# A change to a kernel

A Trainium2 kernel in raw Bass. Each change is traced through the code before it is run; then its result is given, and at the end why.

## The inputs

From the reference program:

~~~python
kernel_name = 'mk_decoder_postln_d1_seqx_r8_a3af19'
~~~

The reference program's inputs, by name, type and shape:

~~~text
x: float32 [128, 64, 128]
ctx_1024: float32 [128, 64, 128]
L0_attn_W_attn: float32 [128, 384]
L0_attn_W_proj: float32 [128, 128]
L0_xattn_WQ: float32 [128, 1024]
L0_xattn_WK: float32 [128, 1024]
L0_xattn_WV: float32 [128, 1024]
L0_xattn_WO: float32 [1024, 128]
L0_xattn_bO: float32 [128]
L0_ffn_router_w: float32 [16, 128]
L0_ffn_router_b: float32 [16]
L0_ffn_expert_w: float32 [16, 128, 128]
~~~

## The kernel

This version passes the check below.

~~~python
from contextlib import ExitStack
import concourse.bass as bass
from concourse import mybir
P = 128
ALU = mybir.AluOpType
ACT = mybir.ActivationFunctionType
AX = mybir.AxisListType
F32 = mybir.dt.float32
F32R = mybir.dt.float32r
C = 128
T = 64
B = 128
H = 16
J = H // 2
E = 16
TOP = 6
NB = 4
NR = NB // 2
TOK = NB * T
NT = B // NB
HD = C // H
DK = 64
LN_EPS = 1e-5
TOP_EPS = 1e-10
GATE_STEPS = 22
ADD_STEPS = 10
K_IDENT = 0
K_CAUSAL = K_IDENT + P
K_QMASK = K_CAUSAL + T
K_KMASK = K_QMASK + J
K_COLS = K_KMASK + 2
JOBS = [
    ("Q", "G0", "l1"), ("K", "G1", "l1"), ("V", "M1", "l1"), ("X1T", "M0", "l2"), ("S2_0", "S", "l2"),
    ("VB0", "G0", "l1"), ("VB1", "G1", "l1"), ("S1_0", "T0", "l1"), ("VB2", "G0", "l1"), ("VB3", "G1", "l1"),
    ("S1_1", "T1", "l1"), ("S2_1", "S", "l2"),
    ("Z0", "G0", "l1"), ("Z1", "G1", "l1"), ("S1_2", "T0", "l1"), ("Z2", "G0", "l1"), ("Z3", "G1", "l1"),
    ("FF0", "G0", "ff"), ("Z4", "G1", "l1"), ("S1_3", "T1", "l1"), ("Z5", "G0", "l1"), ("FF1", "G1", "ff"),
    ("Z6", "G0", "l1"), ("PT0a", "T0", "l2"), ("FF2", "G1", "ff"), ("PT0b", "T1", "l2"), ("Z7", "G0", "l1"),
    ("FF3", "G1", "ff"), ("AC0", "", "l2"),
    ("PT1a", "T0", "l2"), ("PT1b", "T1", "l2"), ("VB4", "G0", "l1"), ("FF4", "G1", "ff"), ("AC1", "M1", "l2"),
    ("FF5", "G0", "ff"), ("VB5", "G1", "l1"), ("FF6", "G0", "ff"), ("Y", "M0", "l1"), ("VB6", "G1", "l1"),
    ("X2T", "M1", "l2"), ("FF7", "G0", "ff"), ("PR", "M0", "l1"), ("VB7", "G1", "l1"), ("LG", "M1", "l2"),
]
BANK = {job: bank for job, bank, _ in JOBS}
BANKS = ["G0", "G1", "S", "T0", "T1", "M0", "M1"]
def stages(turn):
    return {s for s, t in (("l1", turn + 1), ("l2", turn), ("ff", turn - 1), ("out", turn - 2)) if 0 <= t < NT}
def fills(bank, on, before=None):
    n = 0
    for job, b, stage in JOBS:
        if job == before:
            break
        n += b == bank and stage in on
    return n
ALL = {"l1", "l2", "ff", "out"}
def earlier(turn, job):
    bank = BANK[job]
    first = fills(bank, stages(-1)) + fills(bank, stages(0))
    if isinstance(turn, int) and not 1 <= turn <= NT - 2:
        n = sum(fills(bank, stages(u)) for u in range(-1, turn))
        return n + fills(bank, stages(turn), job)
    return (turn - 1) * fills(bank, ALL) + (first + fills(bank, ALL, job))
def decoder(nc, x, x_t, ctx_t, w_attn, w_proj, wq_t, wk_t, wv_t, wo, b_o, router_t, router_b, expert_w, consts, out):
    ctx = ExitStack()
    with ctx:
        def sb(name, shape, dt=F32):
            return ctx.enter_context(nc.sbuf_tensor(name, shape, dt))
        def sem(name):
            return ctx.enter_context(nc.semaphore(name))
        ps = {}
        for b in BANKS:
            ps[b] = ctx.enter_context(nc.psum_tensor("ps_" + b, [P, 1024 if b == "S" else 512], F32))
        full = {b: sem("full_" + b) for b in BANKS}
        emptied = {b: sem("emptied_" + b) for b in BANKS}
        const = sb("const", [P, K_COLS])
        ident = const[:, K_IDENT:K_IDENT + P]
        causal = const[:, K_CAUSAL:K_CAUSAL + T]
        qmask = const[:, K_QMASK:K_QMASK + J]
        kmask = const[:, K_KMASK:K_KMASK + 2]
        w_attn_sb = sb("w_attn_sb", [P, 3 * C])
        w_proj_sb = sb("w_proj_sb", [P, 2, C])
        w_qk_hi, w_qk_lo = sb("w_qk_hi", [P, 2 * C], F32R), sb("w_qk_lo", [P, 2 * C], F32R)
        bo_sb = sb("bo_sb", [P, C])
        rb_sb = sb("rb_sb", [P, E])
        router_sb = sb("router_sb", [P, E])
        a_hi, a_lo = sb("a_hi", [P, H, C], F32R), sb("a_lo", [P, H, C], F32R)
        vo_hi, vo_lo = sb("vo_hi", [P, 2, J * C], F32R), sb("vo_lo", [P, 2, J * C], F32R)
        ex_hi, ex_lo = sb("ex_hi", [P, E * C], F32R), sb("ex_lo", [P, E * C], F32R)
        x_sb = sb("x_sb", [P, NR, C])
        xT = sb("xT", [P, NB, 2, T])
        cT = sb("cT", [P, TOK])
        xT_hi, xT_lo = sb("xT_hi", [P, TOK], F32R), sb("xT_lo", [P, TOK], F32R)
        cT_hi, cT_lo = sb("cT_hi", [P, TOK], F32R), sb("cT_lo", [P, TOK], F32R)
        qm = sb("qm", [P, NB, J, T])
        kp = sb("kp", [P, NB, 2, T])
        vp = sb("vp", [P, NB, J, 32])
        relu = sb("relu", [P, 2, J * T])
        allowed = sb("allowed", [P, J * T])
        poly = sb("poly", [P, J * T])
        p1 = sb("p1", [P, NB, J * T])
        yT = sb("yT", [P, 2, TOK])
        r1 = sb("r1", [P, NR, C])
        x1 = sb("x1", [P, NR, C])
        x1b = sb("x1b", [P, NR, C])
        x1T = sb("x1T", [P, TOK])
        z = sb("z", [P, NB, H, T])
        p2 = sb("p2", [P, NR, H * T])
        p2T = sb("p2T", [P, NR, J, P])
        vb_raw = sb("vb_raw", [P, NR, 2, J * C])
        vb = sb("vb", [P, NB, J * C])
        r2 = sb("r2", [P, NR, C])
        x2 = sb("x2", [P, NR, C])
        x2T = sb("x2T", [P, TOK])
        x2T_hi, x2T_lo = sb("x2T_hi", [P, TOK], F32R), sb("x2T_lo", [P, TOK], F32R)
        weighted = sb("weighted", [P, NR, E * C])
        base3, r3 = sb("base3", [P, NR, C]), sb("r3", [P, NR, C])
        x3 = sb("x3", [P, NR, C])
        rowmax, rowsum, rowinv = sb("rowmax", [P, NR, H]), sb("rowsum", [P, NR, H]), sb("rowinv", [P, NR, H])
        stats, mv, rstd = sb("stats", [P, 3, NR, 6]), sb("mv", [P, 3, NR, 2]), sb("rstd", [P, 3, NR])
        power, one, scratch = sb("power", [P, NR]), sb("one", [P, 1]), sb("scratch", [P, 1])
        logit = sb("logit", [P, NR, E])
        lmax, lsum, linv = sb("lmax", [P, NR]), sb("lsum", [P, NR]), sb("linv", [P, NR])
        prob, left = sb("prob", [P, NR, E + 2]), sb("left", [P, NR, E + 2])
        best = sb("best", [P, NR, 8])
        gate = sb("gate", [P, NR, E])
        tsum, tinv = sb("tsum", [P, NR]), sb("tinv", [P, NR])
        gsum, ginv, geps = sb("gsum", [P, NR]), sb("ginv", [P, NR]), sb("geps", [P, NR])
        wq_ld, wk_ld = weighted[:, 0, 0:J * C], weighted[:, 0, J * C:2 * J * C]
        wv_ld, wo_ld = weighted[:, 1, 0:J * C], weighted[:, 1, J * C:2 * J * C]
        ex_ld = z[:].rearrange("p b h t -> p (b h t)")[:, 0:E * C]
        w_in, expert_in = sem("w_in"), sem("expert_in")
        zeroed, power_set = sem("zeroed"), sem("power_set")
        product_ready, product_hi, product_read = sem("product_ready"), sem("product_hi"), sem("product_read")
        weights_hi, weights_split = sem("weights_hi"), sem("weights_split")
        x_in, xT_in, cT_in = sem("x_in"), sem("xT_in"), sem("cT_in")
        xT_hi_ready, xT_split = sem("xT_hi_ready"), sem("xT_split")
        cT_hi_ready, cT_split = sem("cT_hi_ready"), sem("cT_split")
        relu_ready, square_ready, allowed_ready, p1_ready = sem("relu_ready"), sem("square_ready"), sem("allowed_ready"), sem("p1_ready")
        x1_ready, x1b_ready = sem("x1_ready"), sem("x1b_ready")
        vb_in = sem("vb_in")
        rowmax_ready, exp_ready, rowsum_ready, rowinv_ready, p2_ready = sem("rowmax_ready"), sem("exp_ready"), sem("rowsum_ready"), sem("rowinv_ready"), sem("p2_ready")
        x2_ready, x2T_hi_ready, x2T_split = sem("x2_ready"), sem("x2T_hi_ready"), sem("x2T_split")
        logit_exp_ready, gate_steps = sem("logit_exp_ready"), sem("gate_steps")
        weighted_ready, add_steps = sem("weighted_ready"), sem("add_steps")
        x3_ready, out_done = sem("x3_ready"), sem("out_done")
        ln_stats, ln_var, ln_eps, ln_rstd = ([sem(f"ln{n}_{what}") for n in (1, 2, 3)] for what in ("stats", "var", "eps", "rstd"))
        N_SETUP = 2 * H // 4
        def wait(eng, s, n):
            if not (isinstance(n, int) and n == 0):
                eng.wait_ge(s, n)
        def wait_full(eng, turn, job):
            wait(eng, full[BANK[job]], earlier(turn, job) + 1)
        def wait_emptied(eng, turn, job):
            wait(eng, emptied[BANK[job]], earlier(turn, job) + 1)
        def turns(eng, body):
            for i in range(-1, 3):
                body(i)
            with eng.Fori(3, NT - 2) as i:
                body(i)
            for i in range(NT - 2, NT + 2):
                body(i)
        def product_hi_part(n):
            what, par, q = n // 4, n % 2, n // 2 % 2
            src = ps[("G0", "G1")[par]][:].rearrange("p (j c) -> p j c", j=4)
            if what == 0:
                return a_hi[:].rearrange("p (j e) c -> p e j c", e=2)[:, par, 4 * q:4 * q + 4], src, float(DK) ** -0.5
            return vo_hi[:, par, 512 * q:512 * q + 512].rearrange("p (j c) -> p j c", j=4), src, 1.0
        def product_lo_part(n):
            what, par, q = n // 4, n % 2, n // 2 % 2
            if what == 0:
                return a_lo[:].rearrange("p (j e) c -> p e j c", e=2)[:, par, 4 * q:4 * q + 4]
            return vo_lo[:, par, 512 * q:512 * q + 512].rearrange("p (j c) -> p j c", j=4)
        def on(turn):
            return stages(turn) if isinstance(turn, int) else ALL
        tile_x = x.rearrange("(t r h) s c -> t (h s) r c", r=NR, h=2)
        tile_out = out.rearrange("(t r h) s c -> t (h s) r c", r=NR, h=2)
        def at(ap, t):
            return ap[bass.ds(t, 1)][0]
        block = ctx.enter_context(nc.Block())
        @block.sync
        def _(sp):
            for dst, src in ((const[:], consts), (w_attn_sb[:], w_attn), (wq_ld, wq_t), (wk_ld, wk_t), (wv_ld, wv_t),
                             (wo_ld.rearrange("p (j c) -> p j c", j=J), wo.rearrange("(j p) c -> p j c", p=P)),
                             (router_sb[:], router_t),
                             (bo_sb[:], b_o.partition_broadcast(P)), (rb_sb[:], router_b.partition_broadcast(P))):
                sp.dma_start(dst, src).then_inc(w_in, 16)
            sp.wait_ge(zeroed, 1)
            for g in range(4):
                sp.dma_start(w_proj_sb[32 * g:32 * g + 16], w_proj.rearrange("(a g c) n -> g c a n", a=2, g=4)[g]).then_inc(w_in, 16)
            sp.dma_start(ex_ld.rearrange("p (e n) -> p e n", e=E), expert_w.rearrange("e p n -> p e n")).then_inc(expert_in, 16)
            def load(t):
                sp.dma_start(cT[:], at(ctx_t, t)).then_inc(cT_in, 16)
                sp.dma_start(xT[:], at(x_t, t)).then_inc(xT_in, 16)
            def load_x(t):
                sp.dma_start(x_sb[:], at(tile_x, t)).then_inc(x_in, 16)
            load(0)
            load_x(0)
            def body(i):
                t = i + 1
                more = not isinstance(i, int) or t + 1 < NT
                if "l1" in on(i) and more:
                    sp.wait_ge(cT_split, t + 1)
                    sp.wait_ge(xT_split, t + 1)
                    wait_full(sp, i, "V")
                    load(t + 1)
                if "out" in on(i):
                    sp.wait_ge(x3_ready, NR * (i - 1))
                    sp.dma_start(at(tile_out, i - 2), x3[:]).then_inc(out_done, 16)
                def place(r):
                    for half in range(2):
                        for par in range(2):
                            sp.dma_start(vb[64 * par:64 * par + 64, 2 * r + half], vb_raw[64 * half:64 * half + 64, r, par]).then_inc(vb_in, 16)
                if "l1" in on(i):
                    if "l2" in on(i):
                        wait_full(sp, i, "AC1")
                    wait_emptied(sp, i, "VB3")
                    place(0)
                    if more:
                        wait_emptied(sp, i, "PR")
                        load_x(t + 1)
                    wait_emptied(sp, i, "VB7")
                    place(1)
            turns(sp, body)
            sp.wait_ge(out_done, 16 * NT)
        @block.tensor
        def _(pe):
            def mm(o, l, r, start=True, stop=True):
                return pe.matmul(o, l, r, start=start, stop=stop)
            def mm3(o, l_hi, l_lo, r_hi, r_lo):
                mm(o, l_hi, r_hi, True, False)
                mm(o, l_hi, r_lo, False, False)
                return mm(o, l_lo, r_hi, False, True)
            pe.wait_ge(w_in, 16 * 13)
            for n in range(N_SETUP):
                what, par, q = n // 4, n % 2, n // 2 % 2
                rows = slice(64 * par, 64 * par + 64)
                left_w, right_w = ((wk_ld, wq_ld), (wv_ld, wo_ld))[what]
                if n >= 2:
                    pe.wait_ge(product_read, n - 1)
                for k in range(4):
                    j = 4 * q + k
                    cols = slice(C * j, C * j + C)
                    last = mm(ps[("G0", "G1")[par]][:, C * k:C * k + C], left_w[rows, cols], right_w[rows, cols])
                last.then_inc(product_ready, 1)
            pe.wait_ge(product_read, N_SETUP)
            pe.wait_ge(weights_split, 2)
            def body(i):
                t = i + 1
                tf = i - 1
                def q():
                    pe.wait_ge(xT_split, t + 1)
                    return mm3(ps["G0"][:, 0:TOK], w_qk_hi[:, 0:C], w_qk_lo[:, 0:C], xT_hi[:], xT_lo[:])
                def k():
                    return mm3(ps["G1"][:, 0:TOK], w_qk_hi[:, C:2 * C], w_qk_lo[:, C:2 * C], xT_hi[:], xT_lo[:])
                def v():
                    pe.wait_ge(xT_in, 16 * (t + 1))
                    for b in range(NB):
                        last = mm(ps["M1"][:, C * b:C * b + C], xT[:, b].rearrange("p a t -> p (a t)"), w_attn_sb[:, 2 * C:3 * C])
                    return last
                def s1(b):
                    wait_emptied(pe, i, "Q")
                    wait_emptied(pe, i, "K")
                    return mm(ps[("T0", "T1")[b % 2]][:], kp[:, b].rearrange("p a t -> p (a t)"), qm[:, b].rearrange("p j t -> p (j t)"))
                def y():
                    wait_emptied(pe, i, "V")
                    pe.wait_ge(p1_ready, NB * (t + 1))
                    out_y = ps["M0"][:].rearrange("p (a n) -> p a n", a=2)
                    for b in range(NB):
                        for j in range(J):
                            a, g = j // 4, j % 4
                            last = mm(out_y[32 * g:32 * g + 32, a, T * b:T * b + T], vp[:, b, j], p1[:, b, T * j:T * j + T])
                    return last
                def pr():
                    wait_emptied(pe, i, "Y")
                    for r in range(NR):
                        for a in range(2):
                            last = mm(ps["M0"][:, C * r:C * r + C], yT[:, a, P * r:P * r + P], w_proj_sb[:, a], a == 0, a == 1)
                    return last
                def x1_turn():
                    pe.wait_ge(x1_ready, NR * (i + 1))
                    for r in range(NR):
                        last = pe.transpose(ps["M0"][:, P * r:P * r + P], x1[:, r], ident)
                    return last
                def z_heads(n):
                    for k in range(2):
                        last = mm3(ps[BANK[f"Z{n}"]][:, TOK * k:TOK * k + TOK], a_hi[:, 2 * n + k], a_lo[:, 2 * n + k], cT_hi[:], cT_lo[:])
                    return last
                def vb_part(n):
                    pe.wait_ge(cT_split, t + 1)
                    r, par, q = n // 4, n // 2 % 2, n % 2
                    cols, rows = slice(512 * q, 512 * q + 512), slice(P * r, P * r + P)
                    return mm3(ps[BANK[f"VB{n}"]][:], cT_hi[:, rows], cT_lo[:, rows], vo_hi[:, par, cols], vo_lo[:, par, cols])
                def s2(r):
                    wait_emptied(pe, i, "X1T")
                    wait_emptied(pe, i - 1, "Z7")
                    for q in range(2):
                        for h in range(2):
                            b = 2 * r + h
                            last = mm(ps["S"][64 * h:64 * h + 64, 512 * q:512 * q + 512], x1T[:, T * b:T * b + T],
                                      z[:, b, 8 * q:8 * q + 8].rearrange("p h t -> p (h t)"))
                    return last
                def p2_turn(r, q):
                    pe.wait_ge(p2_ready, NR * i + r + 1)
                    for k in range(4):
                        j = 4 * q + k
                        last = pe.transpose(ps[("T0", "T1")[q]][:, P * k:P * k + P], p2[:, r, P * j:P * j + P], ident)
                    return last
                def ac(r):
                    pe.wait_ge(vb_in, 128 * (i + 1))
                    wait_emptied(pe, i, f"PT{r}b")
                    for j in range(J):
                        for h in range(2):
                            last = mm(ps["M1"][64 * h:64 * h + 64, C * r:C * r + C], p2T[:, r, j, T * h:T * h + T],
                                      vb[:, 2 * r + h, C * j:C * j + C], j == 0, j == J - 1)
                    return last
                def x2_turn():
                    pe.wait_ge(x2_ready, NR * (i + 1))
                    for r in range(NR):
                        last = pe.transpose(ps["M1"][:, P * r:P * r + P], x2[:, r], ident)
                    return last
                def lg():
                    wait_emptied(pe, i, "X2T")
                    for r in range(NR):
                        last = mm(ps["M1"][:, E * r:E * r + E], x2T[:, P * r:P * r + P], router_sb[:])
                    return last
                def ff(n):
                    pe.wait_ge(x2T_split, tf + 1)
                    r, q = n // 4, n % 4
                    rows, cols = slice(P * r, P * r + P), slice(512 * q, 512 * q + 512)
                    return mm3(ps[BANK[f"FF{n}"]][:], x2T_hi[:, rows], x2T_lo[:, rows], ex_hi[:, cols], ex_lo[:, cols])
                work = {"Q": q, "K": k, "V": v, "Y": y, "PR": pr, "X1T": x1_turn, "X2T": x2_turn, "LG": lg,
                        "S2_0": lambda: s2(0), "S2_1": lambda: s2(1), "AC0": lambda: ac(0), "AC1": lambda: ac(1),
                        "PT0a": lambda: p2_turn(0, 0), "PT0b": lambda: p2_turn(0, 1),
                        "PT1a": lambda: p2_turn(1, 0), "PT1b": lambda: p2_turn(1, 1)}
                for job, bank, stage in JOBS:
                    if stage not in on(i):
                        continue
                    if job == "AC0":
                        wait(pe, emptied["M1"], earlier(i, "AC1"))
                    elif job != "AC1":
                        wait(pe, emptied[bank], earlier(i, job))
                    if job in work:
                        last = work[job]()
                    elif job[0] == "Z":
                        last = z_heads(int(job[1:]))
                    elif job[:2] == "VB":
                        last = vb_part(int(job[2:]))
                    elif job[:2] == "S1":
                        last = s1(int(job[3:]))
                    else:
                        last = ff(int(job[2:]))
                    if bank:
                        last.then_inc(full[bank], 1)
            turns(pe, body)
        @block.scalar
        def _(act):
            def copy(dst, src, scale=1.0):
                return nc.scalar.activation(dst, src, ACT.Copy, scale=scale)
            act.wait_ge(w_in, 16 * 13)
            copy(w_qk_hi[:], w_attn_sb[:, 0:2 * C]).then_inc(weights_hi, 1)
            for n in range(N_SETUP):
                act.wait_ge(product_ready, n + 1)
                copy(*product_hi_part(n)).then_inc(product_hi, 1)
            act.wait_ge(expert_in, 16)
            copy(ex_hi[:], ex_ld).then_inc(weights_hi, 1)
            def body(i):
                t, f = i + 1, i - 1
                def exp(r):
                    wait_emptied(act, i, f"S2_{r}")
                    nc.scalar.activation(p2[:, r], p2[:, r], ACT.Exp).then_inc(exp_ready, 1)
                def relu_square(b):
                    wait_full(act, i, f"S1_{b}")
                    nc.scalar.activation(relu[:, b % 2], ps[BANK[f"S1_{b}"]][:], ACT.Relu).then_inc(relu_ready, 1)
                    act.wait_ge(relu_ready, NB * t + b + 1)
                    nc.scalar.activation(relu[:, b % 2], relu[:, b % 2], ACT.Square).then_inc(square_ready, 1)
                def move(job, dst, src, scale=1.0):
                    wait_full(act, i, job)
                    copy(dst, src, scale).then_inc(emptied[BANK[job]], 1)
                def move_z(n):
                    bank = ps[BANK[f"Z{n}"]][:].rearrange("p (h b t) -> p h b t", h=2, b=NB)
                    move(f"Z{n}", z[:, :, 2 * n:2 * n + 2].rearrange("p b h t -> p h b t"), bank)
                def move_p2T(r, q):
                    job = f"PT{r}" + "ab"[q]
                    move(job, p2T[:, r, 4 * q:4 * q + 4].rearrange("p j n -> p (j n)"), ps[BANK[job]][:])
                def move_vb(n):
                    if n == 0:
                        wait(act, vb_in, 128 * t)
                    r, par, q = n // 4, n // 2 % 2, n % 2
                    move(f"VB{n}", vb_raw[:, r, par, 512 * q:512 * q + 512], ps[BANK[f"VB{n}"]][:])
                def move_keys():
                    wait_full(act, i, "K")
                    keys = ps["G1"][:, 0:TOK].rearrange("p (b t) -> p b t", b=NB)
                    copy(kp[:, :, 0], keys, kmask[:, 0:1])
                    copy(kp[:, :, 1], keys, kmask[:, 1:2]).then_inc(emptied["G1"], 1)
                def move_values():
                    wait_full(act, i, "V")
                    values = ps["M1"][:].rearrange("p (b j c) -> p b j c", b=NB, j=J)
                    copy(vp[0:64, :, :, 0:HD], values[0:64, :, :, 0:HD])
                    copy(vp[64:128, :, :, HD:2 * HD], values[64:128, :, :, HD:2 * HD]).then_inc(emptied["M1"], 1)
                def logit_exp():
                    act.wait_ge(gate_steps, GATE_STEPS * i + 2)
                    nc.scalar.activation(logit[:], logit[:], ACT.Exp).then_inc(logit_exp_ready, 1)
                steps = [
                    ("l1", move_keys), ("l1", move_values), ("l2", lambda: move("X1T", x1T[:], ps["M0"][:, 0:TOK])),
                    ("l1", lambda: move_vb(0)), ("l1", lambda: move_vb(1)), ("l2", lambda: exp(0)),
                    ("l1", lambda: relu_square(0)), ("l1", lambda: move_vb(2)), ("l1", lambda: move_vb(3)),
                    ("l1", lambda: relu_square(1)), ("l1", lambda: move_z(0)), ("l1", lambda: move_z(1)),
                    ("l1", lambda: relu_square(2)), ("l1", lambda: move_z(2)), ("l2", lambda: exp(1)),
                    ("l1", lambda: move_z(3)), ("l1", lambda: move_z(4)), ("l1", lambda: relu_square(3)),
                    ("l1", lambda: move_z(5)), ("l1", lambda: move_z(6)),
                    ("l2", lambda: move_p2T(0, 0)), ("l2", lambda: move_p2T(0, 1)), ("l1", lambda: move_z(7)),
                    ("l2", lambda: move_p2T(1, 0)), ("l2", lambda: move_p2T(1, 1)), ("l1", lambda: move_vb(4)),
                    ("l1", lambda: move_vb(5)), ("l1", lambda: move("Y", yT[:].rearrange("p a n -> p (a n)"), ps["M0"][:], 1e-3)),
                    ("l1", lambda: move_vb(6)), ("l2", lambda: move("X2T", x2T[:], ps["M1"][:, 0:TOK])), ("l1", lambda: move_vb(7)),
                    ("l2", logit_exp),
                ]
                for stage, step in steps:
                    if stage in on(i):
                        step()
            turns(act, body)
        @block.vector
        def _(dve):
            V = nc.vector
            V.memset(w_proj_sb[:], 0.0).then_inc(zeroed, 1)
            V.memset(vp[:], 0.0)
            V.memset(prob[:], -1.0).then_inc(zeroed, 1)
            dve.wait_ge(zeroed, 2)
            dve.wait_ge(w_in, 16 * 13)
            dve.wait_ge(weights_hi, 1)
            V.tensor_tensor(w_qk_lo[:], w_attn_sb[:, 0:2 * C], w_qk_hi[:].bitcast(F32), ALU.subtract).then_inc(weights_split, 1)
            for n in range(N_SETUP):
                dve.wait_ge(product_hi, n + 1)
                hi, src, scale = product_hi_part(n)
                V.scalar_tensor_tensor(product_lo_part(n), src, scale, hi.bitcast(F32), ALU.mult, ALU.subtract).then_inc(product_read, 1)
            dve.wait_ge(weights_hi, 2)
            V.tensor_tensor(ex_lo[:], ex_ld, ex_hi[:].bitcast(F32), ALU.subtract).then_inc(weights_split, 1)
            def body(i):
                t, f = i + 1, i - 1
                def hold_wait():
                    V.memset(scratch[:], 0.0)
                def norm_stats(n, src):
                    for r in range(NR):
                        V.bn_stats(stats[:, n - 1, r], src[:, r]).then_inc(ln_stats[n - 1], 1)
                def norm_var(n, tile):
                    dve.wait_ge(ln_stats[n - 1], NR * (tile + 1))
                    hold_wait()
                    for r in range(NR):
                        V.bn_aggr(mv[:, n - 1, r], stats[:, n - 1, r]).then_inc(ln_var[n - 1], 1)
                    dve.wait_ge(ln_var[n - 1], NR * (tile + 1))
                    V.tensor_scalar(rstd[:, n - 1], mv[:, n - 1, :, 1], LN_EPS, None, ALU.add).then_inc(ln_eps[n - 1], 1)
                def norm_apply(n, tile, src, dst, done):
                    dve.wait_ge(ln_rstd[n - 1], tile + 1)
                    for r in range(NR):
                        V.tensor_scalar(dst[:, r], src[:, r], mv[:, n - 1, r, 0:1], rstd[:, n - 1, r:r + 1], ALU.subtract, ALU.mult).then_inc(done, 1)
                def row_max(r):
                    wait_full(dve, i, f"S2_{r}")
                    scores = ps["S"][:].rearrange("p (h k) -> p h k", h=H)
                    V.tensor_reduce(rowmax[:, r], scores, AX.X, ALU.max).then_inc(rowmax_ready, 1)
                    dve.wait_ge(rowmax_ready, NR * i + r + 1)
                    V.tensor_tensor(p2[:, r].rearrange("p (h k) -> p h k", h=H), scores,
                                    rowmax[:, r].unsqueeze(2).broadcast_to([P, H, T]), ALU.subtract).then_inc(emptied["S"], 1)
                def row_sum(r):
                    dve.wait_ge(exp_ready, NR * i + r + 1)
                    V.tensor_reduce(rowsum[:, r], p2[:, r].rearrange("p (h k) -> p h k", h=H), AX.X, ALU.add).then_inc(rowsum_ready, 1)
                    dve.wait_ge(rowsum_ready, NR * i + r + 1)
                    V.reciprocal(rowinv[:, r], rowsum[:, r]).then_inc(rowinv_ready, 1)
                def polymax(b):
                    bank, name = ps[BANK[f"S1_{b}"]][:], BANK[f"S1_{b}"]
                    wait(dve, p1_ready, NB * t + b)
                    dve.wait_ge(relu_ready, NB * t + b + 1)
                    V.scalar_tensor_tensor(allowed[:].rearrange("p (j n) -> p j n", j=J), bank.rearrange("p (j n) -> p j n", j=J), -100.0,
                                           causal.unsqueeze(1).broadcast_to([P, J, T]), ALU.is_ge, ALU.mult).then_inc(allowed_ready, 1)
                    dve.wait_ge(square_ready, NB * t + b + 1)
                    V.scalar_tensor_tensor(poly[:], bank, -0.01, relu[:, b % 2], ALU.mult, ALU.max).then_inc(emptied[name], 1)
                    dve.wait_ge(allowed_ready, NB * t + b + 1)
                    wait_emptied(dve, i, f"S1_{b}")
                    V.scalar_tensor_tensor(p1[:, b], poly[:], 1.0, allowed[:], ALU.add, ALU.mult).then_inc(p1_ready, 1)
                def weigh(n):
                    r, q = n // 4, n % 4
                    job = f"FF{n}"
                    wait_full(dve, i, job)
                    if n == 0:
                        dve.wait_ge(gate_steps, GATE_STEPS * (f + 1))
                    V.tensor_tensor(weighted[:, r, 512 * q:512 * q + 512].rearrange("p (e c) -> p e c", e=4),
                                    ps[BANK[job]][:].rearrange("p (e c) -> p e c", e=4),
                                    gate[:, r, 4 * q:4 * q + 4].unsqueeze(2).broadcast_to([P, 4, C]), ALU.mult).then_inc(emptied[BANK[job]], 1)
                def gates(tile, first, end):
                    for k in range(first, end):
                        if k:
                            dve.wait_ge(gate_steps, GATE_STEPS * tile + k)
                        gate_step(k).then_inc(gate_steps, 1)
                def by_row(a, n=E):
                    return a[:].unsqueeze(2).broadcast_to([P, NR, n])
                def gate_step(k):
                    if k == 0:
                        return V.tensor_reduce(lmax[:], logit[:], AX.X, ALU.max)
                    if k == 1:
                        return V.tensor_tensor(logit[:], logit[:], by_row(lmax), ALU.subtract)
                    if k == 2:
                        dve.wait_ge(logit_exp_ready, f + 1)
                        return V.tensor_reduce(lsum[:], logit[:], AX.X, ALU.add)
                    if k == 3:
                        return V.reciprocal(linv[:], lsum[:])
                    if k == 4:
                        return V.tensor_tensor(prob[:, :, 0:E], logit[:], by_row(linv), ALU.mult)
                    if k in (5, 6):
                        hold_wait()
                        return V.max(best[:, k - 5], prob[:, k - 5, 0:E])
                    if k == 7:
                        return V.tensor_reduce(tsum[:], best[:, :, 0:TOP], AX.X, ALU.add)
                    if k == 8:
                        return V.memset(best[:, :, TOP:8], -1.0)
                    if k in (9, 10):
                        hold_wait()
                        return V.match_replace(left[:, k - 9], best[:, k - 9], prob[:, k - 9], 0.0)
                    if k == 11:
                        return V.tensor_scalar(tsum[:], tsum[:], TOP_EPS, None, ALU.add)
                    if k == 12:
                        return V.tensor_tensor(gate[:], prob[:, :, 0:E], left[:, :, 0:E], ALU.subtract)
                    if k == 13:
                        return V.reciprocal(tinv[:], tsum[:])
                    if k == 14:
                        return V.tensor_tensor(gate[:], gate[:], by_row(tinv), ALU.mult)
                    if k == 15:
                        return V.tensor_reduce(gsum[:], gate[:], AX.X, ALU.add)
                    if k == 16:
                        return V.tensor_scalar(geps[:], gsum[:], TOP_EPS, None, ALU.mult)
                    if k == 17:
                        return V.tensor_scalar(gsum[:], gsum[:], TOP_EPS, None, ALU.max)
                    if k == 18:
                        return V.reciprocal(ginv[:], gsum[:])
                    if k == 19:
                        return V.tensor_tensor(gate[:], gate[:], by_row(ginv), ALU.mult)
                    if k == 20:
                        wait(dve, add_steps, ADD_STEPS * f)
                    return V.tensor_scalar(base3[:, k - 20], x2[:, k - 20], geps[:, k - 20:k - 19], None, ALU.add)
                def move_logits():
                    wait_full(dve, i, "LG")
                    V.tensor_tensor(logit[:], ps["M1"][:, 0:NR * E].rearrange("p (r e) -> p r e", r=NR),
                                    rb_sb[:].unsqueeze(1).broadcast_to([P, NR, E]), ALU.add).then_inc(emptied["M1"], 1)
                l1, l2, ff, last3 = ("l1" in on(i)), ("l2" in on(i)), ("ff" in on(i)), ("out" in on(i))
                if l1:
                    wait_full(dve, i, "Q")
                    V.tensor_tensor(qm[:], ps["G0"][:, 0:TOK].rearrange("p (b t) -> p b t", b=NB).unsqueeze(2).broadcast_to([P, NB, J, T]),
                                    qmask.unsqueeze(1).unsqueeze(3).broadcast_to([P, NB, J, T]), ALU.mult).then_inc(emptied["G0"], 1)
                if ff:
                    gates(f, 2, 4)
                if l2:
                    row_max(0)
                if ff:
                    gates(f, 4, 9)
                if l1:
                    polymax(0)
                if ff:
                    gates(f, 9, 12)
                if l2:
                    row_sum(0)
                if ff:
                    gates(f, 12, 14)
                if l1:
                    polymax(1)
                if ff:
                    gates(f, 14, 16)
                if l2:
                    row_max(1)
                if ff:
                    gates(f, 16, GATE_STEPS)
                if l1:
                    polymax(2)
                if ff:
                    weigh(0)
                if l2:
                    row_sum(1)
                if last3:
                    dve.wait_ge(add_steps, ADD_STEPS * (f))
                    norm_stats(3, r3)
                if l1:
                    polymax(3)
                if last3:
                    norm_var(3, i - 2)
                if ff:
                    weigh(1)
                    weigh(2)
                    weigh(3)
                if last3:
                    wait(dve, out_done, 16 * (i - 2))
                    norm_apply(3, i - 2, r3, x3, x3_ready)
                if ff:
                    weigh(4)
                if l2:
                    wait_full(dve, i, "AC1")
                    dve.wait_ge(x1b_ready, i + 1)
                    V.tensor_tensor(r2[:].rearrange("p r c -> p (r c)"), ps["M1"][:, 0:NR * C], x1b[:].rearrange("p r c -> p (r c)"), ALU.add).then_inc(emptied["M1"], 1)
                    wait_emptied(dve, i, "AC1")
                    norm_stats(2, r2)
                    norm_var(2, i)
                if ff:
                    weigh(5)
                    weigh(6)
                if l2:
                    norm_apply(2, i, r2, x2, x2_ready)
                if ff:
                    weigh(7)
                if l1:
                    wait_full(dve, i, "PR")
                    dve.wait_ge(x_in, 16 * (t + 1))
                    V.tensor_tensor(r1[:].rearrange("p r c -> p (r c)"), ps["M0"][:, 0:NR * C], x_sb[:].rearrange("p r c -> p (r c)"), ALU.add).then_inc(emptied["M0"], 1)
                    wait_emptied(dve, i, "PR")
                    norm_stats(1, r1)
                    norm_var(1, t)
                if l2:
                    move_logits()
                    wait_emptied(dve, i, "LG")
                    gates(i, 0, 2)
                if l1:
                    norm_apply(1, t, r1, x1, x1_ready)
            turns(dve, body)
        @block.gpsimd
        def _(pool):
            G = nc.gpsimd
            G.memset(one[:], 1.0)
            G.memset(power[:], -0.5).then_inc(power_set, 1)
            pool.wait_ge(power_set, 1)
            def split(hi, lo, src, hi_ready, done, n):
                G.tensor_tensor(hi, src, one[:].unsqueeze(1).broadcast_to([P, NB, T]), ALU.mult).then_inc(hi_ready, 1)
                pool.wait_ge(hi_ready, n)
                G.tensor_tensor(lo, src, hi.bitcast(F32), ALU.subtract).then_inc(done, 1)
            x_columns = [xT_hi[:].rearrange("p (b t) -> p b t", b=NB), xT_lo[:].rearrange("p (b t) -> p b t", b=NB), xT[:, :, 0]]
            c_columns, x2_columns = ([a[:].rearrange("p (b t) -> p b t", b=NB) for a in three] for three in ((cT_hi, cT_lo, cT), (x2T_hi, x2T_lo, x2T)))
            pool.wait_ge(xT_in, 16)
            split(*x_columns, xT_hi_ready, xT_split, 1)
            def body(i):
                t, f = i + 1, i - 1
                l1, l2, ff = ("l1" in on(i)), ("l2" in on(i)), ("ff" in on(i))
                def root(n, tile):
                    pool.wait_ge(ln_eps[n - 1], tile + 1)
                    G.tensor_tensor(rstd[:, n - 1], rstd[:, n - 1], power[:], ALU.pow).then_inc(ln_rstd[n - 1], 1)
                def normalize(r):
                    pool.wait_ge(rowinv_ready, NR * i + r + 1)
                    weights = p2[:, r].rearrange("p (h k) -> p h k", h=H)
                    G.tensor_tensor(weights, weights, rowinv[:, r].unsqueeze(2).broadcast_to([P, H, T]), ALU.mult).then_inc(p2_ready, 1)
                def add_experts(tile, r):
                    done = ADD_STEPS * tile + 5 * r
                    for k, width in enumerate((8, 4, 2, 1)):
                        a, b = weighted[:, r, 0:width * C], weighted[:, r, width * C:2 * width * C]
                        G.tensor_tensor(a, a, b, ALU.add).then_inc(add_steps, 1)
                        pool.wait_ge(add_steps, done + k + 1)
                    if r == 0:
                        wait(pool, x3_ready, NR * tile)
                    G.tensor_tensor(r3[:, r], weighted[:, r, 0:C], base3[:, r], ALU.add).then_inc(add_steps, 1)
                if l1:
                    pool.wait_ge(cT_in, 16 * (t + 1))
                    if not (isinstance(i, int) and t == 0):
                        wait_full(pool, i - 1, "VB7")
                    split(*c_columns, cT_hi_ready, cT_split, t + 1)
                if "out" in on(i):
                    wait_emptied(pool, i - 1, "FF7")
                    add_experts(i - 2, 1)
                if l2:
                    normalize(0)
                if l1 and (not isinstance(i, int) or t + 1 < NT):
                    pool.wait_ge(xT_in, 16 * (t + 2))
                    wait_full(pool, i, "V")
                    split(*x_columns, xT_hi_ready, xT_split, t + 2)
                if l2:
                    normalize(1)
                if "out" in on(i):
                    root(3, i - 2)
                if ff:
                    wait_emptied(pool, i, "FF3")
                    add_experts(f, 0)
                if l2:
                    root(2, i)
                    wait_emptied(pool, i, "X2T")
                    if ff:
                        wait_full(pool, i, "FF7")
                    split(*x2_columns, x2T_hi_ready, x2T_split, i + 1)
                if l1:
                    root(1, t)
                    pool.wait_ge(x1_ready, NR * (t + 1))
                    G.tensor_tensor(x1b[:], x1[:], bo_sb[:].unsqueeze(1).broadcast_to([P, NR, C]), ALU.add).then_inc(x1b_ready, 1)
            turns(pool, body)
def constants():
    import numpy as np
    p = np.arange(P)
    k = np.zeros((P, K_COLS), np.float32)
    k[:, K_IDENT:K_IDENT + P] = np.eye(P)
    k[:, K_CAUSAL:K_CAUSAL + T] = (p % T)[:, None] <= np.arange(T)[None, :]
    k[:, K_QMASK:K_QMASK + J] = ((p // (2 * HD))[:, None] == np.arange(J)[None, :]) * np.float32(HD ** -0.5)
    k[:, K_KMASK:K_KMASK + 2] = (p // HD % 2)[:, None] == np.arange(2)[None, :]
    return k
def kernel(x, ctx_1024, L0_attn_W_attn, L0_attn_W_proj, L0_xattn_WQ, L0_xattn_WK, L0_xattn_WV, L0_xattn_WO,
           L0_xattn_bO, L0_ffn_router_w, L0_ffn_router_b, L0_ffn_expert_w):
    import numpy as np
    import concourse.bacc as bacc
    from concourse.bass_utils import run_bass_kernel_spmd
    def columns(a):
        return np.asarray(a).reshape(NT, TOK, C).transpose(0, 2, 1)
    def by_pair(w):
        return np.asarray(w).T.reshape(J, P, C).transpose(1, 0, 2).reshape(P, J * C)
    twice = np.repeat(columns(x).reshape(NT, C, NB, 1, T), 2, axis=3)
    arrays = {
        "x": x, "x_t": twice, "ctx_t": columns(ctx_1024), "w_attn": L0_attn_W_attn, "w_proj": L0_attn_W_proj,
        "wq_t": by_pair(L0_xattn_WQ), "wk_t": by_pair(L0_xattn_WK), "wv_t": by_pair(L0_xattn_WV), "wo": L0_xattn_WO,
        "b_o": L0_xattn_bO, "router_t": np.asarray(L0_ffn_router_w).T, "router_b": L0_ffn_router_b,
        "expert_w": L0_ffn_expert_w, "consts": constants(),
    }
    arrays = {n: np.ascontiguousarray(a) for n, a in arrays.items()}
    nc = bacc.Bacc("TRN2", target_bir_lowering=False, num_devices=1)
    args = {n: nc.dram_tensor("in_" + n, a.shape, mybir.dt.from_np(a.dtype), kind="ExternalInput").ap() for n, a in arrays.items()}
    out = nc.dram_tensor("out_0", (B, T, C), F32, kind="ExternalOutput").ap()
    decoder(nc, out=out, **args)
    r = run_bass_kernel_spmd(nc, [{"in_" + n: a for n, a in arrays.items()}], core_ids=[0])
    return r.results[0]["out_0"]
~~~

## The check

Each version is built for the chip and then run in the instruction-level simulator with its race detector on. The run must end, and the outputs must be finite and agree with the reference within bounds. A version can fail by a data race, a semaphore race, a deadlock, NaN or inf, wrong values, a read of memory that it has not written, or a refusal by the build. The simulator fills memory that was never written with NaN and refuses most reads of bytes that still belong to an earlier tile.

## Change 1, to the kernel above

~~~diff
--- before.py
+++ after.py
@@ -31,15 +31,16 @@
 K_COLS = K_KMASK + 2
 JOBS = [
     ("Q", "G0", "l1"), ("K", "G1", "l1"), ("V", "M1", "l1"), ("X1T", "M0", "l2"), ("S2_0", "S", "l2"),
-    ("VB0", "G0", "l1"), ("VB1", "G1", "l1"), ("S1_0", "T0", "l1"), ("VB2", "G0", "l1"), ("VB3", "G1", "l1"),
-    ("S1_1", "T1", "l1"), ("S2_1", "S", "l2"),
-    ("Z0", "G0", "l1"), ("Z1", "G1", "l1"), ("S1_2", "T0", "l1"), ("Z2", "G0", "l1"), ("Z3", "G1", "l1"),
-    ("FF0", "G0", "ff"), ("Z4", "G1", "l1"), ("S1_3", "T1", "l1"), ("Z5", "G0", "l1"), ("FF1", "G1", "ff"),
-    ("Z6", "G0", "l1"), ("PT0a", "T0", "l2"), ("FF2", "G1", "ff"), ("PT0b", "T1", "l2"), ("Z7", "G0", "l1"),
-    ("FF3", "G1", "ff"), ("AC0", "", "l2"),
-    ("PT1a", "T0", "l2"), ("PT1b", "T1", "l2"), ("VB4", "G0", "l1"), ("FF4", "G1", "ff"), ("AC1", "M1", "l2"),
-    ("FF5", "G0", "ff"), ("VB5", "G1", "l1"), ("FF6", "G0", "ff"), ("Y", "M0", "l1"), ("VB6", "G1", "l1"),
-    ("X2T", "M1", "l2"), ("FF7", "G0", "ff"), ("PR", "M0", "l1"), ("VB7", "G1", "l1"), ("LG", "M1", "l2"),
+    ("VB0", "G0", "l1"), ("VB1", "G1", "l1"), ("S1_0", "T0", "l1"), ("VB2", "G0", "l1"),
+    ("VB3", "G1", "l1"), ("S1_1", "T1", "l1"), ("S2_1", "S", "l2"), ("VB4", "G0", "l1"),
+    ("Z0", "G1", "l1"), ("S1_2", "T0", "l1"), ("Z1", "G0", "l1"), ("VB5", "G1", "l1"),
+    ("Z2", "G0", "l1"), ("S1_3", "T1", "l1"), ("Z3", "G1", "l1"), ("VB6", "G0", "l1"),
+    ("Z4", "G1", "l1"), ("FF0", "G0", "ff"), ("PT0a", "T0", "l2"), ("Z5", "G1", "l1"),
+    ("PT0b", "T1", "l2"), ("FF1", "G0", "ff"), ("Z6", "G1", "l1"), ("FF2", "G0", "ff"),
+    ("AC0", "", "l2"), ("PT1a", "T0", "l2"), ("FF3", "G1", "ff"), ("PT1b", "T1", "l2"),
+    ("FF4", "G0", "ff"), ("AC1", "M1", "l2"), ("FF5", "G1", "ff"), ("Z7", "G0", "l1"),
+    ("Y", "M0", "l1"), ("FF6", "G1", "ff"), ("X2T", "M1", "l2"), ("FF7", "G0", "ff"),
+    ("PR", "M0", "l1"), ("VB7", "G1", "l1"), ("LG", "M1", "l2"),
 ]
 BANK = {job: bank for job, bank, _ in JOBS}
 BANKS = ["G0", "G1", "S", "T0", "T1", "M0", "M1"]
@@ -404,14 +405,14 @@
                     ("l1", move_keys), ("l1", move_values), ("l2", lambda: move("X1T", x1T[:], ps["M0"][:, 0:TOK])),
                     ("l1", lambda: move_vb(0)), ("l1", lambda: move_vb(1)), ("l2", lambda: exp(0)),
                     ("l1", lambda: relu_square(0)), ("l1", lambda: move_vb(2)), ("l1", lambda: move_vb(3)),
-                    ("l1", lambda: relu_square(1)), ("l1", lambda: move_z(0)), ("l1", lambda: move_z(1)),
-                    ("l1", lambda: relu_square(2)), ("l1", lambda: move_z(2)), ("l2", lambda: exp(1)),
-                    ("l1", lambda: move_z(3)), ("l1", lambda: move_z(4)), ("l1", lambda: relu_square(3)),
-                    ("l1", lambda: move_z(5)), ("l1", lambda: move_z(6)),
-                    ("l2", lambda: move_p2T(0, 0)), ("l2", lambda: move_p2T(0, 1)), ("l1", lambda: move_z(7)),
-                    ("l2", lambda: move_p2T(1, 0)), ("l2", lambda: move_p2T(1, 1)), ("l1", lambda: move_vb(4)),
-                    ("l1", lambda: move_vb(5)), ("l1", lambda: move("Y", yT[:].rearrange("p a n -> p (a n)"), ps["M0"][:], 1e-3)),
-                    ("l1", lambda: move_vb(6)), ("l2", lambda: move("X2T", x2T[:], ps["M1"][:, 0:TOK])), ("l1", lambda: move_vb(7)),
+                    ("l1", lambda: relu_square(1)), ("l1", lambda: move_vb(4)), ("l1", lambda: move_z(0)),
+                    ("l1", lambda: relu_square(2)), ("l1", lambda: move_z(1)), ("l1", lambda: move_vb(5)),
+                    ("l1", lambda: move_z(2)), ("l2", lambda: exp(1)), ("l1", lambda: relu_square(3)),
+                    ("l1", lambda: move_z(3)), ("l1", lambda: move_vb(6)), ("l1", lambda: move_z(4)),
+                    ("l2", lambda: move_p2T(0, 0)), ("l1", lambda: move_z(5)), ("l2", lambda: move_p2T(0, 1)),
+                    ("l1", lambda: move_z(6)), ("l2", lambda: move_p2T(1, 0)), ("l2", lambda: move_p2T(1, 1)),
+                    ("l1", lambda: move_z(7)), ("l1", lambda: move("Y", yT[:].rearrange("p a n -> p (a n)"), ps["M0"][:], 1e-3)),
+                    ("l2", lambda: move("X2T", x2T[:], ps["M1"][:, 0:TOK])), ("l1", lambda: move_vb(7)),
                     ("l2", logit_exp),
                 ]
                 for stage, step in steps:
@@ -567,8 +568,6 @@
                     gates(f, 16, GATE_STEPS)
                 if l1:
                     polymax(2)
-                if ff:
-                    weigh(0)
                 if l2:
                     row_sum(1)
                 if last3:
@@ -579,6 +578,7 @@
                 if last3:
                     norm_var(3, i - 2)
                 if ff:
+                    weigh(0)
                     weigh(1)
                     weigh(2)
                     weigh(3)
@@ -596,10 +596,10 @@
                     norm_var(2, i)
                 if ff:
                     weigh(5)
+                if l2:
+                    norm_apply(2, i, r2, x2, x2_ready)
+                if ff:
                     weigh(6)
-                if l2:
-                    norm_apply(2, i, r2, x2, x2_ready)
-                if ff:
                     weigh(7)
                 if l1:
                     wait_full(dve, i, "PR")
~~~

### Trace

1. The diff, hunk by hunk.
   - `JOBS`: the order and banks of the `VB`, `Z` and `FF` jobs change. It touches banks G0 and G1 and the counts built from `earlier` for those two banks. T0, T1, S, M0 and M1 keep their own sequences.
   - Scalar `steps`: the moves are reordered, writing `vb_raw`, `z`, `p2T`, `yT`, `x2T`.
   - Vector: `weigh(0)` moves from after `polymax(2)` to after `norm_var(3, i - 2)`.
   - Vector: `norm_apply(2, ...)` moves before `weigh(6)`.

2. Job census.
   - G0 is now Q, VB0, VB2, VB4, Z1, Z2, VB6, FF0, FF1, FF2, FF4, Z7, FF7: 13 jobs.
   - G1 is K, VB1, VB3, Z0, VB5, Z3, Z4, Z5, Z6, FF3, FF5, FF6, VB7: 13 jobs.
   - Each of VB0-7, Z0-7 and FF0-7 appears once. The old lists also give 13 and 13.

3. Do the counts stay right on special turns? NT is 32.
   - Turn -1 has only l1: G0 gets VB0, VB2, VB4, Z1, Z2, VB6, Z7 and Q, 8 fills. G1 gets K, VB1, VB3, Z0, VB5, Z3-Z6, VB7, 10 fills.
   - Turn 0 adds l2, with no G fills beyond these, so turn 1 starts at 16 and 20.
   - At turn 1, `(turn - 1) * 13 + first` gives 16 and 20. At turn 3 in the loop it gives 42 for G0: 16 + 2*13.
   - Turn 30 uses the formula with all stages on. Turns 31 and 32 are summed explicitly. At turn 3, S2 waits with `i - 1` = 2, also a full turn.

4. Can an increment of one engine stand in for another's on `emptied["G0"]`, fed by vector and scalar? Before each job the tensor queue runs `wait(pe, emptied[bank], earlier(i, job))`, so a bank holds one undrained fill at a time. FF4 is not written until `weigh(2)` has counted, and Z7 not until `weigh(4)` has. Increments are serial, thresholds unambiguous, and a write never meets a reader in its bank.

5. Does the scalar order agree with the tensor order?
   - Tensor: VB0, VB1, S1_0, VB2, VB3, S1_1, VB4, Z0, S1_2, Z1, VB5, Z2, S1_3, Z3, VB6, Z4, PT0a, Z5, PT0b, Z6, PT1a, PT1b, Z7, Y, X2T, VB7.
   - Scalar: the same sequence, with `exp(0)` before `relu_square(0)` and `exp(1)` between `move_z(2)` and `relu_square(3)`.
   - `exp(1)` needs `row_max(1)`, which follows `polymax(1)` on vector. `polymax(2)` needs `relu_square(2)`, ahead of `exp(1)`. `row_sum(1)` needs `exp(1)` and precedes `polymax(3)`, whose relu follows `exp(1)`. No loop.

6. Can the late `weigh(0)` close a cycle in a middle turn?
   - FF1 waits for it in G0. Before it, vector needs `polymax(3)` (S1_3, ahead of FF0) and `add_steps` of tile i-2, which Pool does before `normalize(0)` using FF7 of turn i-1.
   - `norm_var(3)` waits only on vector's own statistics.
   - PT0a needs `normalize(0)`, fed by `row_sum(0)`; PT0b needs T1 emptied by `polymax(3)`. All precede `weigh(0)`.
   - FF3 needs Z6 drained. Scalar reaches `move_z(6)` after PT0b, issued before FF1. PT1a needs `normalize(1)`, fed by `row_sum(1)`. Open.

7. The latter half of that turn.
   - `norm_apply(3)` after `weigh(3)` needs `root(3)`, which Pool runs before waiting for FF3. Pool's `add_experts(f, 0)` then waits for `x3_ready`, given before `weigh(4)`.
   - AC1 waits for PT1b drained; vector drains AC1 after `weigh(4)`, and FF4 precedes AC1. FF5 needs `weigh(3)`.
   - `norm_apply(2)` after `weigh(5)` needs `root(2)`, behind `add_experts(f, 0)`; nothing there needs FF6.
   - FF6 waits for `weigh(5)`, X2T for `x2_ready`, and vector gives `x2_ready` before asking for FF6. FF7 needs Z7 drained, which scalar does before Y.
   - PR needs Y drained, VB7 needs `weigh(6)`, and LG needs X2T drained. The chain ends.

8. Edge turns. In turn -1 the vector work is Q, four polymax and PR; besides Pool's splits and the loads, each tensor job needs only scalar drains or those. In turn 31 no Z or VB exists, so FF1 waits for `weigh(0)` and FF3 finds G1 drained. Turn 32 has FF and out: Pool runs `add_experts(30, 1)`, then `root(3)`, then waits for FF3. Turn 33 waits on FF7 of turn 32, counted explicitly. All end.

9. Is `z`, single-buffered, overwritten while S2 reads it? S2_1 stands before Z0, and `move_z(0)` waits for Z0 full. The Trainium skill's TensorE page says matmuls start and complete in program order, so S2_1 has finished reading. The next S2 waits for Z7 of turn i-1; Z7 is still scalar's last Z move, and the PSUM page calls that queue strict FIFO, so z0-z6 are covered.

10. Is `vb_raw` touched too early by `VB4`, now much sooner? `move_vb(0)` waits for `vb_in` at 128*t, which is both places of the previous tile. At t = 1 that is 8 DMAs of 16. `place(0)` reads only row 0 after VB3; `place(1)` reads row 1 after VB7, behind VB4-VB6 on scalar. `vb` is rewritten only after AC1 full.

11. Does Pool overwrite `cT_hi` under a late Z7? It waits for VB7 of turn i-1, which still follows Z7 on the tensor queue. `x2T_hi` waits for FF7, still the last FF.

12. `weighted` and `gate`. Gate step 20 waits for `ADD_STEPS * f`, both rows of tile i-2, before `weigh(0)`, old place or new. The `n == 0` wait on `gate_steps` travels with it. FF2 (G0) and FF3 (G1) differ in bank, yet `weigh(2)` precedes `weigh(3)` in the FIFO vector queue, so Pool's FF3 wait covers row 0.

13. `x2` WAR for the earlier `norm_apply(2)`: base3 reads it at gate steps 20 and 21, which vector's own `gate_steps` wait in `weigh(0)` covers before `norm_apply(2)`. X2T of turn i-1 precedes AC1 of turn i, whose full count was waited for. `mv` and `rstd` are guarded by `ln_rstd`. `weigh(6)` shares none of these bytes.

14. Weighing up: no operand, shape or engine is new, and every drain is reachable. The riskiest access is the Z0 move into `z` after S2_1, closed by `wait_full` on Z0 with in-order matmuls. The riskiest wait is X2T against FF6, closed by `norm_apply(2)` preceding `weigh(6)`. A pass is forecast.

Verdict before the run: it passes the check (chance of passing: 94 in 100).

### Result

The version passed the check.

## Why change 1 passed

A near version deadlocked:

~~~text
DeadlockException: Deadlock detected!
simulate(): machine quiescent with 21 timeline(s) still parked — deadlock:
  core 0 I-2283: parked on SemWait { wait: SyncWait { sync_type: semaphore, id: 104, ant_name: Some("full_T1"), wait_mode: sem_ge_imm, wait_value: Some(7), wait_reg: None }, receive_overhead_ns: 8 }
  core 0 I-2827: parked on SemWait { wait: SyncWait { sync_type: semaphore, id: 106, ant_name: Some("full_M1"), wait_mode: sem_ge_imm, wait_value: Some(3), wait_reg: None }, receive_overhead_ns: 11 }
[cut]
~~~

From that version to this one:

~~~diff
--- before.py
+++ after.py
@@ -38,5 +38,5 @@
     ("Z4", "G1", "l1"), ("FF0", "G0", "ff"), ("PT0a", "T0", "l2"), ("Z5", "G1", "l1"),
     ("PT0b", "T1", "l2"), ("FF1", "G0", "ff"), ("Z6", "G1", "l1"), ("FF2", "G0", "ff"),
-    ("AC0", "T1", "l2"), ("PT1a", "T0", "l2"), ("FF3", "G1", "ff"), ("PT1b", "T1", "l2"),
+    ("AC0", "", "l2"), ("PT1a", "T0", "l2"), ("FF3", "G1", "ff"), ("PT1b", "T1", "l2"),
     ("FF4", "G0", "ff"), ("AC1", "M1", "l2"), ("FF5", "G1", "ff"), ("Z7", "G0", "l1"),
     ("Y", "M0", "l1"), ("FF6", "G1", "ff"), ("X2T", "M1", "l2"), ("FF7", "G0", "ff"),
~~~

The change rewrites the `JOBS` lines around AC0, and each entry's bank feeds the `full` increment, every later `earlier` value and, except for AC0 and AC1, the tensor queue's drain wait. The code's rule is that every counted fill needs exactly one drain increment. AC0 fills M1 as the first part of AC1's fill and has no drain of its own. `("AC0", "", "l2")` leaves it out of `fills`, and `if bank:` skips its increment.

The near version lists AC0 under "T1". In turn -1, S1_1 and S1_3 give T1 two fills. In turn 0, S1_1, S1_3 and PT0b bring `emptied["T1"]` to 5. AC0 then raises `full["T1"]` to 6, but nothing increments `emptied["T1"]` for it. PT1b needs `earlier(i, "PT1b")` = 6 drains and only 5 ever come, so the tensor queue stops there.

The message fits. `full_T1` at 7 is the wait of `move_p2T(1, 1)` for PT1b. `full_M1` at 3 is the wait for AC1, after V in turns -1 and 0; the tensor queue never reaches AC1. The parked tensor wait is not in the printed part of the message.

With the empty bank, PT1b needs 5 and gets 5. The other reordered waits also end: for example, `norm_apply(2, ...)` precedes `weigh(6)`, so X2T's data does not depend on a later drain.

On a chip. No chip run of this version is shown, and a pass in the simulator leaves that open.

The trace in hindsight. The forecast was right. Steps 5 to 8 decided it by following the new tensor order against scalar, vector and Pool; the fill counts of steps 2 and 3 recount correctly.

Step 4 is false in "Before each job the tensor queue runs `wait(pe, emptied[bank], earlier(i, job))`": AC0 waits on `emptied["M1"]` with `earlier(i, "AC1")`, and AC1 has no such wait in the job loop. The claim holds for G0 and G1.

Step 1 said T1 keeps its sequence, which is true, but no step checked AC0's empty bank, where the near version hangs. The pass settles, for the simulator only, the cycle doubts of steps 6 and 7 and the reuse doubts of steps 9 to 13. No step rested on left-out lines.

To carry over. When a job table that drives semaphore counts is reordered, recount per bank that each listed fill has one drain increment, and check that a job which only adds to another job's fill stays uncounted.
